# A change to a kernel

A Trainium2 kernel in raw Bass for eight cores. Each change is traced through the code before it is run; then its result is given, and at the end why.

## The inputs

From the reference program:

~~~python
kernel_name = 'mk_sandwich_d1_jaxref_1024_da26eb'
def setup_inputs(seed: int = 0):
    np.random.seed(seed)
    _w = jnp.asarray
    def _L0_attn_setup():
        import jax, jax.numpy as jnp
        import numpy as np
        import math
        EMB = 1024
        HEADS = 16
        W_STD = 0.02
        key = jax.random.key(seed)
        kx, kk, kq, kv, ku = jax.random.split(key, 5)
        b, t, e = (2, 2048, EMB)
        x = jax.random.normal(kx, (b, t, e), dtype=jnp.float32)
        Wk = jax.random.normal(kk, (e, e), dtype=jnp.float32) * W_STD
        Wq = jax.random.normal(kq, (e, e), dtype=jnp.float32) * W_STD
        lim = 1.0 / math.sqrt(e)
        Wv = jax.random.uniform(kv, (e, e), dtype=jnp.float32, minval=-lim, maxval=lim)
        Wu = jax.random.uniform(ku, (e, e), dtype=jnp.float32, minval=-lim, maxval=lim)
        bu = jnp.zeros((e,), dtype=jnp.float32)
        return {'x': x, 'Wk': Wk, 'Wq': Wq, 'Wv': Wv, 'Wu': Wu, 'bu': bu}
    _L0_attn_in = _L0_attn_setup()
    def _L0_ffn_setup():
        import jax, jax.numpy as jnp
        import numpy as np
        R = 64
        key = jax.random.key(seed)
        k1, k2, k3 = jax.random.split(key, 3)
        B, S, D_IN, D_OUT = (8, 4096, 1024, 1024)
        x = jax.random.normal(k1, (B, S, D_IN), dtype=jnp.float32)
        weight = jax.random.normal(k2, (D_OUT, D_IN), dtype=jnp.float32) * (1.0 / np.sqrt(D_IN))
        disha = jax.random.normal(k3, (R, D_OUT), dtype=jnp.float32) * 0.01
        return {'x': x, 'weight': weight, 'disha': disha}
    _L0_ffn_in = _L0_ffn_setup()
    _d = {
        "L0_attn_x": _L0_attn_in["x"],
        "L0_attn_Wk": _L0_attn_in["Wk"],
        "L0_attn_Wq": _L0_attn_in["Wq"],
        "L0_attn_Wv": _L0_attn_in["Wv"],
        "L0_attn_Wu": _L0_attn_in["Wu"],
        "L0_attn_bu": _L0_attn_in["bu"],
        "L0_ffn_weight": _L0_ffn_in["weight"],
        "L0_ffn_disha": _L0_ffn_in["disha"],
    }
    _x0 = _d["L0_attn_x"]
    _d["L0_attn_x"] = jax.random.normal(jax.random.fold_in(jax.random.key(seed), 1), (16, 2048, 1024), dtype=_x0.dtype)
    del _x0
    return _d
~~~

## The kernel

This version passes the check below. Parts that the changes do not touch are left out, as marked.

~~~python
import contextlib
import numpy as np
import ml_dtypes
import concourse.bass as bass
import concourse.mybir as mybir
from concourse.bass_utils import run_bass_kernel_spmd
F32 = mybir.dt.float32
BF16 = mybir.dt.bfloat16
AF = mybir.ActivationFunctionType
ALU = mybir.AluOpType
NB = 2
T = 2048
D = 1024
NTC = 16
NDC = 8
NFC = 8
NW = 4
NUN = NB * NW * NFC
NST = 16
NG = NUN * NST
NGL = NG - NFC * NST
NIT = NB * NTC
QR = 10
EPS = 1e-5
SCALE = 0.125
class Chain:
    def __init__(self, eng, sem):
        self.eng, self.sem, self.n = eng, sem, 0
    def tick(self, inst):
        inst.then_inc(self.sem, 1)
        self.n += 1
    def wait(self):
        self.eng.wait_ge(self.sem, self.n)
class Timetable:
    def __init__(self):
        self.order = []
        self.at = {}
        self.fill = [[] for _ in range(NG)]
        self.head = [[] for _ in range(4)]
# ... lines 40 to 43 left out
        for n in range(NG // 8 - 1):
            if n % 2 or 8 * n >= NGL:
                self.due.append((8 * n + 10, [("A", n)]))
        for tc in range(NTC):
            self.due.append((self.ln_step(tc) + 12, [("L", tc, 0), ("L", tc, 1)]))
        self.due.sort()
        for c in range(4):
            self.head[c] = [("K", 0, 0, c)]
            if c < 2:
                self.head[c] += [("Q", 0, c, 0)]
            self.head[c] += [("V", 0, 0, 2 * c), ("V", 0, 0, 2 * c + 1)]
            for g in self.head[c]:
                self.enter(g)
        for b in range(NB):
            for w in range(NW):
                self.window(b, w)
        n0 = NIT - 2
        self.tail = [("A", NG // 8 - 1), ("Y", n0, 0), ("Y", n0, 1), ("Y", n0 + 1, 0),
                     ("Y", n0 + 1, 1)]
        for g in self.tail:
            self.enter(g)
        self.services()
    def enter(self, g):
        self.at[g] = len(self.order)
        self.order.append(g)
    @staticmethod
    def step(s):
        if s < NGL:
            u, st = divmod(s, NST)
            return u, st // 8, st % 8
        sub, k = divmod(s - NGL, NST * NFC // 2)
        return NUN - NFC + k // 8, sub, k % 8
    @staticmethod
    def parts(g):
        if g[0] == "gap":
            return g[1]
        if g[0] == "K":
            return NDC - g[2]
        if g[0] == "Q":
            return g[3] + 1
        if g[0] == "A":
            return 2 if 8 * g[1] >= NGL else 4
        if g[0] in ("X", "L"):
            return 4
        return 16 if g[0] == "V" else 8
    @staticmethod
    def weight(g):
        return {"V": 0.5, "X": 0.28, "L": 0.28, "A": 0.28}.get(g[0], 1.0)
    def lay(self, groups, s0, s1):
        def attempt(rate):
            t, ends, due, out = float(s0), list(self.ends), list(self.due), []
            todo = list(groups)
            while todo or (due and due[0][0] < s1):
                if due and due[0][0] <= t:
                    now = due.pop(0)[1]
                elif todo:
                    now = [todo.pop(0)]
                else:
                    t = max(t, due[0][0])
                    continue
                for g in now:
                    if g[0] == "gap":
                        t += g[1]
                        continue
                    t = max(t, ends[-2] + 2)
                    n = self.parts(g)
                    took = max(n * self.weight(g) / rate, 1.0)
                    run = {}
                    for i in range(n):
                        run.setdefault(int(t + i * took / n), []).append(i)
                    out.append((g, run))
                    t += took
                    ends = [ends[-1], max(run)]
            return t, ends, due, out
        lo, hi = 0.5, 40.0
        for _ in range(30):
            mid = (lo + hi) / 2
            if attempt(mid)[0] > s1:
                lo = mid
            else:
                hi = mid
        _, self.ends, self.due, out = attempt(hi)
        for g, run in out:
            self.enter(g)
            for s, i in run.items():
                self.fill[s].append((g, i[0], i[-1] + 1))
            self.done[g] = max(run)
    @staticmethod
    def ln_step(tc):
        return NFC * NST * (1 + tc // 7) + 4 + 18 * (tc % 7)
    def window(self, b, w):
        wi = b * NW + w
        s0 = wi * NFC * NST
        y = [[("Y", (wi - 1) * 4 + t, h) for h in range(2)] for t in range(4)]
        x = [[("X", (wi - 1) * 4 + t, h) for h in range(2)] for t in range(4)]
        f = [[("F", (wi - 1) * 4 + t, h) for h in range(2)] for t in range(4)]
        if w == 0:
            late = [y[0], y[1] + x[0], f[0], y[2] + x[1], f[1], y[3] + x[2], f[2] + x[3],
                    [("gap", 2)] + f[3]]
            for fc in range(NFC):
                g = [("Q", b, 1, 0)] if b and fc == 0 else []
                if fc < 7:
                    g += [("K", b, fc + 1, q) for q in range(4)]
                    g += [("Q", b, 0, fc + 1), ("Q", b, 1, fc + 1)]
                p = fc // 2 + 1
                if p < 4:
                    g += [("V", b, p, 4 * (fc % 2) + i) for i in range(4)]
                if wi:
                    g += late[fc]
                lead = 5 if wi == 0 and fc == 0 else 0
                self.lay(g, s0 + fc * NST + lead, s0 + (fc + 1) * NST - 1)
        elif w < 3:
            q = [("Q", b, w + 1, fc) for fc in range(NFC)]
            self.due += [(s0 + 16 * fc - 15, [q[fc]]) for fc in range(2, NFC)]
            self.due.sort()
            self.lay([q[0], q[1]], s0, s0 + 14)
            gap = ("gap", 2)
            self.lay([*y[0], *y[1], gap, *x[0], gap, *f[0], *y[2], *x[1], gap, *f[1], *y[3], *x[2],
                      gap, *f[2], *x[3], gap, *f[3]], s0 + 15, s0 + 127)
        elif b + 1 < NB:
            gap = ("gap", 2)
            self.lay([], s0, s0 + 14)
            self.lay([*y[0], *y[1], *x[0], gap, *f[0], *y[2], *x[1], gap, *f[1], *y[3], *x[2], gap,
                      *f[2]], s0 + 15, s0 + 94)
            self.lay([*x[3]] + [("K", b + 1, 0, i) for i in range(4)] + [*f[3], ("Q", b + 1, 0, 0)]
                     + [("V", b + 1, 0, i) for i in range(8)], s0 + 94, s0 + 126)
        else:
            gap = ("gap", 2)
            n = NIT - 4
            self.lay([], s0, s0 + 14)
            yl, xl, fl = [[[(k, n + i, h) for h in range(2)] for i in range(2)] for k in "YXF"]
            self.lay([*y[0], *y[1], gap, *x[0], gap, *f[0], *y[2], *x[1], gap, *f[1], *y[3]],
                     s0 + 15, s0 + 73)
            self.lay([*x[2], gap, *f[2], *yl[0], *x[3], gap, *f[3], *yl[1], *xl[0], gap,
                      *fl[0], ("gap", 4), *xl[1], gap, *fl[1]], s0 + 74, s0 + 126)
    def services(self):
        self.dve = [[] for _ in range(NG + len(self.tail) + 1)]
# ... lines 181 to 187 left out
        def put(s, it):
            self.sp[s].append(it)
        def drain(s, upto=None, most=1):
            while chain and (most > 0 or upto in chain):
# ... lines 192 to 194 left out
                if it[0] in ("Lb", "Yb", "Ye", "Fb"):
                    self.pool[s].append(("rs", it[0], it[1]))
                if it[0] == "Fd":
                    put(min(s + 1, max(s, NG)), ("out", it[1]))
                    if it[1] + 2 < NIT:
                        put(min(s + 5, max(s, NG)), ("xo", it[1] + 2))
                elif it[0] == "Lc":
                    if it[1] + 1 < NTC:
                        put(s + 1, ("xl", it[1] + 1))
        def after(g, s):
            if g[0] == "V":
                self.dve[s].append(("ev", g))
                if g[3] == 7 and (g[2] + 2 < 4 or g[1] + 1 < NB):
                    nb, np_ = (g[1], g[2] + 2) if g[2] + 2 < 4 else (g[1] + 1, g[2] - 2)
                    self.pool[s].append(("wv", nb, np_))
            elif g[0] == "K":
                self.dve[s].append(("ev", g))
                if g[3] == 3:
                    nb, nf = (g[1], g[2] + 2) if g[2] + 2 < 8 else (g[1] + 1, g[2] - 6)
                    if nb < NB:
                        self.pool[s].append(("wk", nb, nf))
                        mask.append((s + 6, ("mk", nb, nf)))
            elif g[0] == "Q":
                self.dve[s].append(("ev", g))
                if g[2]:
                    i = self.wq_order.index((g[1], 0 if g[2] == 1 else g[2], g[3])) + 2
                    if i < len(self.wq_order):
                        self.pool[s].append(("wq", i))
                        mask.append((s + 6, ("mq", i)))
            elif g[0] == "Y":
                drain(s, ("Yc", g[1] - 1), 0)
                self.dve[s].append(("ev", g))
                chain.extend([("Ya", g[1])] if g[2] == 0 else
                             [(i, g[1]) for i in ("Yb", "Yc", "Yd", "Ye", "Yf")])
                if g[2] == 1:
                    if (g[1] + 2) // 4 == g[1] // 4 and g[1] + 2 < NIT - 2:
                        put(s + 1 if s < NG else s, ("ao", g[1] + 2))
            elif g[0] == "A":
                self.dve[s].append(("ev", g))
                u, sub, _ = self.step(8 * g[1])
                if not (8 * g[1] >= NGL and sub):
                    put(s + 1 if s < NG else s, ("ob", g[1]))
                if u % NFC == NFC - 1 and not (8 * g[1] >= NGL and sub):
                    n = u // NFC * 4 + (2 * sub if 8 * g[1] >= NGL else 0)
                    put(s + 3 if s < NG else s, ("ao", n))
                    put(s + 3 if s < NG else s, ("ao", n + 1))
            elif g[0] == "X":
                self.dve[s].append(("ev", g))
            elif g[0] == "L":
                self.dve[s].append(("ev", g))
                if g[2] == 1:
                    put(s + 1, ("ls", g[1]))
            else:
                drain(s, ("Fd", g[1] - 1), 0)
                self.dve[s].append(("ev", g))
                chain.extend([("Fa", g[1])] if g[2] == 0 else
                             [("Fb", g[1]), ("Fc", g[1]), ("Fd", g[1])])
        mask = [(0, ("mk", 0, 1)), (0, ("mq", 1)), (7, ("mk", 0, 2)), (7, ("mq", 2))]
        room = 0.0
        self.pool[0] = [("wk", 0, 2), ("wq", 2), ("wv", 0, 2)]
        for s in range(NG):
            u, st = divmod(s, NST)
            wi, fc = divmod(u, NFC)
            k = s - wi * NFC * NST
            if st % 8 == 7:
                self.dve[s].append(("norm", s // 8))
            if 8 <= s < 72 and s % 4 == 0:
                self.pool[s].append(("wu" if s < 40 else "wf", (s - 8) // 4 % 8))
            if wi == 0 and fc == 7 and st < 8:
                chain.append(("weff", st))
            if wi == 1 and k == 0:
                self.sp[s].append(("xo", 0))
                self.sp[s].append(("xo", 1))
# ... lines 268 to 292 left out
        self.rs_at = {}
        for items in self.pool:
            for it in items:
                if it[0] == "rs":
                    self.rs_at[(it[1], it[2])] = len(self.rs_at)
def build_nc():
    tt = Timetable()
    nc = bass.Bass("TRN2", target_bir_lowering=False)
    x_d = nc.dram_tensor("x", [NB, T, D], F32, kind="ExternalInput").ap()
    w_d = {k: nc.dram_tensor(k, [D, D], F32, kind="ExternalInput").ap()
           for k in ("wk", "wq", "wu", "wf")}
    w_d["wv"] = nc.dram_tensor("wv", [512, 2048], F32, kind="ExternalInput").ap()
    bu_d = nc.dram_tensor("bu", [1, D], F32, kind="ExternalInput").ap()
    disha_d = nc.dram_tensor("disha", [64, D], F32, kind="ExternalInput").ap()
    mku_d = nc.dram_tensor("mku", [128, 128], BF16, kind="ExternalInput").ap()
    mkl_d = nc.dram_tensor("mkl", [128, 128], BF16, kind="ExternalInput").ap()
    ln_d = nc.dram_tensor("ln_b", [T, D], BF16).ap()
    o_d = nc.dram_tensor("o_b", [2, D, 512], BF16).ap()
    out_d = nc.dram_tensor("out", [NB, T, D], F32, kind="ExternalOutput").ap()
    es = contextlib.ExitStack()
    def sb(name, shape, dt):
        return es.enter_context(nc.sbuf_tensor(name, shape, dt))
    def pst(name, n):
        return es.enter_context(nc.psum_tensor(name, [128, n], F32))
    def sem(name):
        return es.enter_context(nc.semaphore(name))
    kfm = sb("kfm", [128, NFC * T], BF16)
    vp = sb("vp", [128, NTC * 16 * 65], BF16)
    lnxt = sb("lnxt", [128, NDC * T], BF16)
    qf = sb("qf", [128, QR * 512], BF16)
    wut = sb("wut", [128, NDC * D], BF16)
    wft = sb("wft", [128, NDC * D], BF16)
    wkb = [sb(f"wkb{j}", [128, D], BF16) for j in range(2)]
    wqb = [sb(f"wqb{j}", [128, D], BF16) for j in range(2)]
    wvb = [sb(f"wvb{j}", [128, NDC * 256], BF16) for j in range(2)]
    pt = [sb(f"pt{j}", [128, 1024], BF16) for j in range(4)]
    ob = [sb(f"ob{j}", [128, 512], BF16) for j in range(2)]
    aot = [sb(f"aot{j}", [128, D], BF16) for j in range(2)]
    xt = [sb(f"xt{j}", [128, D], F32) for j in range(3)]
    yt = sb("yt", [128, D], F32)
    xt.append(yt)
    obt = [sb(f"obt{j}", [128, 512], BF16) for j in range(2)]
    lnt = sb("lnt", [128, D], BF16)
    ft = sb("ft", [128, D], F32)
    lnb = [sb(f"lnb{j}", [128, D], BF16) for j in range(3)]
    lnx2 = sb("lnx2", [128, D], BF16)
    bub = sb("bub", [128, D], F32)
    mku = sb("mku_s", [128, 128], BF16)
    mkl = sb("mkl_s", [128, 128], BF16)
# ... lines 342 to 344 left out
    def fam(pfx):
        t = sb(pfx, [128, 2 * 18], F32)
        return [dict(st=t[:, 18 * j:18 * j + 12], mv=t[:, 18 * j + 12:18 * j + 14],
                     mean=t[:, 18 * j + 12:18 * j + 13], var=t[:, 18 * j + 13:18 * j + 14],
                     rstd=t[:, 18 * j + 14:18 * j + 15], nb=t[:, 18 * j + 15:18 * j + 16],
                     ve=t[:, 18 * j + 16:18 * j + 17], nm=t[:, 18 * j + 17:18 * j + 18])
                for j in range(2)]
    fam1, famy, famx, famf = fam("fa"), fam("fy"), fam("fx"), fam("ff")
    psS = [pst("psS0", 1024), pst("psS1", 1024)]
    psO = [pst("psO0", 512), pst("psO1", 512)]
    psF = [pst("psF0", 512), pst("psF1", 512)]
    lnp = [lnb[0], lnb[1], lnb[2], lnx2]
    d2 = aot[0]
    ld_mask, ld_bu, ld_disha = sem("ld_mask"), sem("ld_bu"), sem("ld_disha")
    ld_wk = [sem(f"ld_wk{j}") for j in range(2)]
    ld_wq = [sem(f"ld_wq{j}") for j in range(2)]
    ld_wv = [sem(f"ld_wv{j}") for j in range(2)]
    ld_wu, ld_wf = sem("ld_wu"), sem("ld_wf")
    m_wk, m_wq, d2_rdy, weff = sem("m_wk"), sem("m_wq"), sem("d2_rdy"), sem("weff")
    ld_x = [sem(f"ld_x{j}") for j in range(4)]
    ln1_st, ln1a, ln1b = sem("ln1_st"), sem("ln1a"), sem("ln1b")
    idn_v, tr_mm, tr_ev = sem("idn_v"), sem("tr_mm"), sem("tr_ev")
    st_ln = sem("st_ln")
    ln_ld1 = sem("ln_ld1")
    ones_v = sem("ones_v")
    s_mm, p_exp, av_mm, nrm = sem("s_mm"), sem("p_exp"), sem("av_mm"), sem("nrm")
    f_mm, f_ev = sem("f_mm"), sem("f_ev")
    st_ob = [sem(f"st_ob{j}") for j in range(2)]
    ld_ao = [sem(f"ld_ao{j}") for j in range(2)]
    t_x, t_xe, t_f = sem("t_x"), sem("t_xe"), sem("t_f")
    ln2_b, o_rdy = sem("ln2_b"), sem("o_rdy")
# ... lines 376 to 380 left out
    def sync_program(e):
        def lnx_dst(tc):
            return lnxt[:].rearrange("p (dc t) -> p dc t", dc=NDC)[:, :, tc * 128:(tc + 1) * 128]
# ... lines 384 to 395 left out
        for s in range(NG + len(tt.tail) + 1):
            for it in tt.sp[s]:
                if it[0] == "ao":
# ... lines 399 to 402 left out
                    if n >= 2:
                        e.wait_ge(f_mm, tt.at[("Y", n - 2, 1)] + 1)
                    done = 64 * (wi + 1) if wi < NB * NW - 1 else 64 * (wi + 1 + t // 2)
                    e.wait_ge(st_ob[0], done)
# ... lines 407 to 410 left out
                elif it[0] == "ob":
# ... lines 412 to 415 left out
                    q0, nq = (2 * sub, 2) if 8 * n >= NGL else (0, 4)
                    e.wait_ge(f_ev, tt.at[("A", n)] + 1)
                    if fc == 0 and wi >= 2:
                        e.wait_ge(f_mm, tt.at[("Y", (wi - 2) * 4 + 3, 1)] + 1)
                    e.dma_start(o_d[wi % 2, fc * 128:(fc + 1) * 128, q0 * 128:(q0 + nq) * 128],
                                obt[k % 2][:, 0:nq * 128]).then_inc(st_ob[k % 2], 16)
# ... lines 422 to 426 left out
                elif it[0] == "ls":
                    tc = it[1]
                    e.wait_ge(f_ev, tt.at[("L", tc, 1)] + 1)
                    e.dma_start(ln_d[tc * 128:(tc + 1) * 128, :], lnt[:]).then_inc(st_ln, 16)
                elif it[0] == "xo":
                    n = it[1]
                    if n < 2:
                        e.wait_ge(ln1a, NTC)
                    else:
                        e.wait_ge(st_out[n % 2], 16 * (n // 2))
                    e.dma_start(xt[n % 2][:], x_d[n // NTC, (n % NTC) * 128:(n % NTC + 1) * 128, :]
                                ).then_inc(ld_x[n % 2], 16)
                elif it[0] == "xl":
                    tc = it[1]
                    if tc == 0:
                        e.wait_ge(ln1a, NTC)
                    else:
                        e.wait_ge(ln1b, tc)
                    e.dma_start(xt[2][:], x_d[1, tc * 128:(tc + 1) * 128, :]).then_inc(ld_x[2], 16)
                else:
                    tc = it[1]
                    e.wait_ge(st_ln, 16 * (tc + 1))
                    if tc == 0:
                        e.wait_ge(f_mm, tt.at[("Q", 0, 3, 7)] + 1)
                    e.dma_start(lnx_dst(tc), ln_d[tc * 128:(tc + 1) * 128, :]
                                .rearrange("p (dc t) -> p dc t", dc=NDC)).then_inc(ln_ld1, 16)
        for j in range(2):
            e.wait_ge(st_out[j], 16 * NIT // 2)
    def pe_program(e):
        def s_step(s):
# ... lines 457 to 459 left out
            if u == 0 and sub == 0:
                e.wait_ge(f_ev, max(tt.at[("Q", 0, 0, 0)], tt.at[("K", 0, 0, (2 * j + 1) // 4)]) + 1)
            elif sub == 0 and j == 0:
                e.wait_ge(f_ev, max(tt.at[("Q", b, w, fc)], tt.at[("K", b, fc, 3)]) + 1)
            if s >= 2:
                e.wait_ge(p_exp, s - 1)
# ... lines 466 to 475 left out
        def av_step(s):
            u, sub, j = tt.step(s)
            b, w, fc = u // 32, (u // 8) % 4, u % 8
            n = s // 8
            ps, p = psO[n % 2], pt[s % 4]
            if s == 0:
                e.wait_ge(ones_v, 1)
            if j == 0 and n >= 2:
                e.wait_ge(nrm, n - 1)
            if u == 0 and sub == 0:
                e.wait_ge(f_ev, tt.at[("V", 0, 0, j)] + 1)
            elif sub == 0 and j == 0 and w == 0 and fc % 2 == 0:
                e.wait_ge(f_ev, tt.at[("V", b, fc // 2, 7)] + 1)
            e.wait_ge(p_exp, s + 1)
            for i in range(2):
                kc = 2 * j + i
                for h in range(2):
                    for qb in range(2):
                        v0 = (kc * 16 + fc * 2 + h) * 65
                        c0 = (h * 2 + qb) * 66
                        m = e.matmul(ps[:, c0:c0 + 65],
                                     p[:, h * 512 + i * 256 + qb * 128:
                                       h * 512 + i * 256 + (qb + 1) * 128],
                                     vp[:, v0:v0 + 65],
                                     start=(kc == 0 and h == 0 and qb == 0), stop=(kc == NTC - 1),
                                     skip_group_check=True)
            m.then_inc(av_mm, 1)
        def ln_wait(b, c):
            if b == 0:
                e.wait_ge(tr_ev, 8 * (c + 1))
            else:
                e.wait_ge(ln_ld1, 64 * (c + 1))
        def group(g, lo, hi):
            gi = tt.at[g]
            ps = psF[gi % 2]
            if lo == 0 and gi >= 2:
                e.wait_ge(f_ev, gi - 1)
            if g[0] == "K":
                _, b, fc, q = g
                if lo == 0:
                    e.wait_ge(m_wk, b * NFC + fc + 1)
                    if fc == 0:
                        ln_wait(b, q)
                for i in range(lo, hi):
                    dc = fc + i
# ... lines 521 to 523 left out
            elif g[0] == "Q":
                _, b, w, fc = g
                qi = tt.wq_order.index((b, 0 if w == 1 else w, fc))
                if lo == 0:
                    e.wait_ge(m_wq, qi + 1)
                    if fc == 0 and w < 2:
                        ln_wait(b, w)
                for i in range(lo, hi):
                    m = e.matmul(ps[:, :], wqb[qi % 2][:, i * 128:(i + 1) * 128],
                                 lnxt[:, i * T + w * 512:i * T + (w + 1) * 512],
                                 start=(i == 0), stop=(i == fc))
            elif g[0] == "V":
                _, b, p, tp = g
                if lo == 0:
                    e.wait_ge(ld_wv[p % 2], 16 * (b * 2 + p // 2 + 1))
                    if p == 0:
                        ln_wait(b, tp // 2)
                for i in range(lo, hi):
                    k, dc = divmod(i, NDC)
                    t0 = dc * T + (2 * tp + k) * 128
                    m = e.matmul(ps[:, k * 256:(k + 1) * 256], lnxt[:, t0:t0 + 128],
                                 wvb[p % 2][:, dc * 256:(dc + 1) * 256],
                                 start=(i == 0), stop=(dc == NDC - 1), skip_group_check=True)
            elif g[0] == "A":
                n = g[1]
                u, sub, _ = tt.step(8 * n)
                q0 = 2 * sub if 8 * n >= NGL else 0
                e.wait_ge(nrm, n + 1)
                for i in range(lo, hi):
                    m = e.matmul(ps[:, i * 128:(i + 1) * 128],
                                 ob[u % 2][:, (q0 + i) * 128:(q0 + i + 1) * 128], idn[:],
                                 start=(i == 0), stop=True, skip_group_check=True)
            elif g[0] in ("X", "L"):
                _, n, half = g
                src = lnb[2] if g[0] == "X" else lnb[n % 2]
                if lo == 0:
                    e.wait_ge(ln2_b if g[0] == "X" else ln1b, n + 1)
                for i in range(lo, hi):
                    dc = 4 * half + i
                    m = e.matmul(ps[:, i * 128:(i + 1) * 128], src[:, dc * 128:(dc + 1) * 128],
                                 idn[:], start=(i == 0), stop=True, skip_group_check=True)
            elif g[0] == "Y":
                _, n, half = g
                src, q0 = aot[n % 2], 0
                if n >= NIT - 2:
                    src, q0 = wvb[0], (n % 2) * D
                    if lo == 0:
                        e.wait_ge(f_ev, tt.at[("A", NG // 8 - 1)] + 1)
                elif lo == 0:
                    e.wait_ge(ld_ao[n % 2], 16 * (n // 2 + 1))
                    e.wait_ge(ld_wu, 128)
                for i in range(lo, hi):
                    m = e.matmul(ps[:, :], src[:, q0 + i * 128:q0 + (i + 1) * 128],
                                 wut[:, i * D + half * 512:i * D + (half + 1) * 512],
                                 start=(i == 0), stop=(i == NDC - 1))
            else:
                _, n, half = g
                if lo == 0:
                    e.wait_ge(f_ev, tt.at[("X", n, 1)] + 1)
                    e.wait_ge(weff, 8)
                for i in range(lo, hi):
# ... lines 585 to 587 left out
            if hi == tt.parts(g):
                m.then_inc(f_mm, 1)
        def turn(tc):
            for h in range(2):
# ... lines 592 to 606 left out
        for i, g in enumerate(first):
# ... lines 608 to 610 left out
            if i in (4, 8):
                s_step(i // 2 - 2)
                s_step(i // 2 - 1)
        e.wait_ge(tr_ev, 2 * NTC)
        def paired(s):
            return s // (NFC * NST) % NW == 0
# ... lines 617 to 651 left out
    def act_program(e):
        def normalise(tc):
            e.wait_ge(ln1_st, tc + 1)
            if tc >= 4:
                e.wait_ge(tr_mm, 2 * (tc - 3))
            f = fam1[tc % 2]
            e.activation(lnp[tc % 4][:], xt[tc % 4][:], AF.Identity, bias=f["nb"],
                         scale=f["rstd"]).then_inc(ln1a, 1)
        def turned(tc):
            for h in range(2):
                e.wait_ge(tr_mm, 2 * tc + h + 1)
                dst = lnxt[:].rearrange("p (dc t) -> p dc t", dc=NDC)
                e.activation(dst[:, 4 * h:4 * h + 4, tc * 128:(tc + 1) * 128],
                             psO[h][:, :].rearrange("p (dc t) -> p dc t", dc=4), AF.Copy
                             ).then_inc(tr_ev, 1)
        def exp(s):
            e.wait_ge(s_mm, s + 1)
            if s >= 4:
                e.wait_ge(av_mm, s - 3)
            e.activation(pt[s % 4][:, :], psS[s % 2][:, :], AF.Exp, scale=SCALE
                         ).then_inc(p_exp, 1)
# ... lines 673 to 687 left out
    def dve_program(e):
        own = Chain(e, dve_own)
        def stats(f, src):
            e.bn_stats(f["st"][:, 0:6], src[:, 0:512])
            own.tick(e.bn_stats(f["st"][:, 6:12], src[:, 512:1024]))
        def moments(f):
            own.wait()
            own.tick(e.bn_aggr(f["mv"], f["st"]))
            own.wait()
            e.tensor_scalar(f["ve"], f["var"], EPS, None, ALU.add).then_inc(v_rdy, 1)
        def evict(g):
            gi = tt.at[g]
            ps = psF[gi % 2]
            e.wait_ge(f_mm, gi + 1)
            if g[0] == "K":
                _, b, fc, q = g
                if b:
                    e.wait_ge(s_mm, ((b * NW - 1) * NFC + fc + 1) * NST)
                op = e.tensor_copy(kfm[:, fc * T + q * 512:fc * T + (q + 1) * 512], ps[:, :])
            elif g[0] == "Q":
                _, b, w, fc = g
                u = (b * NW + w) * NFC + fc
                if u >= QR:
                    e.wait_ge(s_mm, (u - QR + 1) * NST)
                op = e.tensor_copy(qf[:, (u % QR) * 512:(u % QR + 1) * 512], ps[:, :])
            elif g[0] == "V":
                _, b, p, tp = g
                if b:
                    e.wait_ge(av_mm, ((b * NW - 1) * NFC + 2 * p + 2) * NST)
                op = e.tensor_copy(
                    vp[:].rearrange("p (tc g c) -> p tc g c", tc=NTC, g=16)
                    [:, 2 * tp:2 * tp + 2, 4 * p:4 * p + 4, 0:64],
                    ps[:, :].rearrange("p (tc g c) -> p tc g c", tc=2, g=4))
            elif g[0] == "A":
                k = a_order.index(g[1])
                w = 128 * tt.parts(g)
                u, sub, _ = tt.step(8 * g[1])
                if 8 * g[1] >= NGL and sub:
                    fc = u % NFC
                    op = e.tensor_copy(wvb[0][:].rearrange("p (t c) -> p t c", t=2)
                                       [:, :, fc * 128:(fc + 1) * 128],
                                       ps[:, 0:w].rearrange("p (t c) -> p t c", t=2))
                else:
                    if k >= 2:
                        e.wait_ge(st_ob[k % 2], 16 * (k // 2))
                    op = e.tensor_copy(obt[k % 2][:, 0:w], ps[:, 0:w])
            elif g[0] == "X":
                _, n, h = g
                if n and h == 0:
                    e.wait_ge(f_mm, tt.at[("F", n - 1, 1)] + 1)
                elif n == 0 and h == 0:
                    e.wait_ge(tr_mm, 2 * NTC)
                op = e.tensor_copy(lnx2[:, h * 512:(h + 1) * 512], ps[:, :])
            elif g[0] == "L":
# ... lines 742 to 745 left out
            elif g[0] == "Y":
# ... lines 747 to 749 left out
                elif h == 0:
                    e.wait_ge(ln1a, NTC)
                op = e.tensor_tensor(yt[:, h * 512:(h + 1) * 512], ps[:, :],
                                     bub[:, h * 512:(h + 1) * 512], ALU.add)
            else:
# ... lines 755 to 757 left out
                op = e.tensor_copy(ft[:, h * 512:(h + 1) * 512], ps[:, :])
            op.then_inc(f_ev, 1)
        def norm(n):
            u, sub, _ = tt.step(8 * n)
            ps, j = psO[n % 2], n % 2
            o4 = ps[:, 0:264].rearrange("p (h qb c) -> p h qb c", h=2, qb=2)
            e.wait_ge(av_mm, (n + 1) * 8)
            own.tick(e.reciprocal(rct[j][:].rearrange("p (h qb) -> p h qb", h=2),
                                  o4[:, :, :, 64]))
            own.wait()
            if 8 * n >= NGL:
                if n - 2 >= NGL // 8:
                    e.wait_ge(f_mm, tt.at[("A", n - 2)] + 1)
                else:
                    e.wait_ge(f_mm, tt.at[("A", 2 * (u - 2) + 1)] + 1)
            elif u >= 2 and sub == 0:
                e.wait_ge(f_mm, tt.at[("A", 2 * (u - 2) + 1)] + 1)
            e.tensor_tensor(ob[u % 2][:, sub * 256:(sub + 1) * 256].rearrange(
                                "p (qb h s) -> p h qb s", qb=2, h=2),
# ... lines 777 to 779 left out
        def mask_wk(b, fc):
            n = b * NFC + fc
            e.wait_ge(ld_wk[n % 2], 16 * (n // 2 + 1))
            e.tensor_mul(wkb[n % 2][:, 0:128], wkb[n % 2][:, 0:128], mkl[:]).then_inc(m_wk, 1)
        def mask_wq(i):
            fc = tt.wq_order[i][2]
            e.wait_ge(ld_wq[i % 2], 16 * (i // 2 + 1))
            c = wqb[i % 2][:, fc * 128:(fc + 1) * 128]
            e.tensor_mul(c, c, mku[:]).then_inc(m_wq, 1)
        def ln1_head(tc):
            f = fam1[tc % 2]
            e.wait_ge(ld_x[tc % 4], 16 * (tc // 4 + 1))
            if tc >= 2:
                e.wait_ge(ln1a, tc - 1)
            stats(f, xt[tc % 4])
            moments(f)
            e.tensor_scalar(f["nm"], f["mean"], -1.0, None, ALU.mult).then_inc(v_rdy, 1)
# ... lines 797 to 815 left out
        for s in range(NG + len(tt.tail) + 1):
            for it in tt.dve[s]:
# ... lines 818 to 832 left out
                elif it[0] == "La":
                    tc = it[1]
                    e.wait_ge(ld_x[2], 64 + 16 * (tc + 1))
                    if tc == 0:
                        e.wait_ge(ln1a, NTC)
                    e.bn_stats(fam1[tc % 2]["st"][:, 0:6], xt[2][:, 0:512])
                elif it[0] == "Lb":
# ... lines 840 to 842 left out
                elif it[0] == "Lc":
# ... lines 844 to 846 left out
                    if tc < 2:
                        e.wait_ge(tr_mm, 2 * NTC)
                    else:
                        e.wait_ge(f_mm, tt.at[("L", tc - 2, 1)] + 1)
                    e.tensor_scalar(lnb[tc % 2][:], xt[2][:], f["mean"], f["rstd"],
                                    ALU.subtract, ALU.mult).then_inc(ln1b, 1)
                elif it[0] == "Ya":
                    n = it[1]
                    e.wait_ge(f_ev, tt.at[("Y", n, 0)] + 1)
                    e.bn_stats(famy[n % 2]["st"][:, 0:6], yt[:, 0:512])
                elif it[0] == "Yb":
                    n = it[1]
                    f = famy[n % 2]
                    e.wait_ge(f_ev, tt.at[("Y", n, 1)] + 1)
                    own.tick(e.bn_stats(f["st"][:, 6:12], yt[:, 512:1024]))
                    moments(f)
# ... lines 863 to 866 left out
                    e.tensor_scalar(f["nb"], f["mean"], f["rstd"], -1.0, ALU.mult, ALU.mult)
# ... lines 868 to 879 left out
                elif it[0] == "Yf":
# ... lines 881 to 885 left out
                    elif n:
                        e.wait_ge(f_mm, tt.at[("X", n - 1, 1)] + 1)
                    else:
                        e.wait_ge(tr_mm, 2 * NTC)
                    e.tensor_scalar(lnb[2][:], xt[n % 2][:], f["mean"], f["rstd"],
                                    ALU.subtract, ALU.mult).then_inc(ln2_b, 1)
# ... lines 892 to 901 left out
                    own.tick(e.tensor_scalar(f["nb"], f["mean"], f["rstd"],
                                             famy[n % 2]["nb"], ALU.mult, ALU.subtract))
                    own.wait()
                    own.tick(e.tensor_scalar(x[:], x[:], f["nb"], None, ALU.subtract))
# ... lines 906 to 908 left out
                elif it[0] == "Fa":
                    n = it[1]
                    e.wait_ge(f_ev, tt.at[("F", n, 0)] + 1)
                    e.bn_stats(famf[n % 2]["st"][:, 0:6], ft[:, 0:512])
                elif it[0] == "Fb":
                    n = it[1]
                    f = famf[n % 2]
                    e.wait_ge(f_ev, tt.at[("F", n, 1)] + 1)
                    own.tick(e.bn_stats(f["st"][:, 6:12], ft[:, 512:1024]))
                    moments(f)
# ... lines 919 to 922 left out
                    own.tick(e.tensor_scalar(f["nb"], f["mean"], f["rstd"],
                                             famy[n % 2]["nb"], ALU.mult, ALU.subtract))
                    own.wait()
                    own.tick(e.tensor_scalar(x[:], x[:], f["nb"], None, ALU.subtract))
# ... lines 927 to 932 left out
    def pool_program(e):
        def load_wk(b, fc):
            n = b * NFC + fc
            if n >= 2:
                pb, pf = divmod(n - 2, NFC)
                e.wait_ge(f_mm, tt.at[("K", pb, pf, 3)] + 1)
            e.dma_start(wkb[n % 2][:, 0:(NDC - fc) * 128],
                        w_d["wk"][fc * 128:(fc + 1) * 128, fc * 128:D]).then_inc(ld_wk[n % 2], 16)
        def load_wq(i):
            fc = tt.wq_order[i][2]
            if i >= 2:
                pb, pw, pf = tt.wq_order[i - 2]
                e.wait_ge(f_mm, tt.at[("Q", pb, 1 if pw == 0 else pw, pf)] + 1)
            e.dma_start(wqb[i % 2][:, 0:(fc + 1) * 128],
                        w_d["wq"][fc * 128:(fc + 1) * 128, 0:(fc + 1) * 128]
                        ).then_inc(ld_wq[i % 2], 16)
        def load_wv(b, p):
            n = b * 4 + p
            if n >= 2:
                e.wait_ge(f_mm, tt.at[("V", (n - 2) // 4, (n - 2) % 4, 7)] + 1)
            e.dma_start(wvb[n % 2][:], w_d["wv"][p * 128:(p + 1) * 128, :]
                        ).then_inc(ld_wv[n % 2], 16)
        own = Chain(e, pool_own)
        own.tick(e.memset(mhalf[:], -0.5))
        own.wait()
        for tc in range(NTC):
            f = fam1[tc % 2]
            e.wait_ge(v_rdy, 2 * tc + 2)
            if tc >= 2:
                e.wait_ge(ln1a, tc - 1)
            own.tick(e.tensor_tensor(f["rstd"], f["ve"], mhalf[:], ALU.pow))
            own.wait()
            e.tensor_tensor(f["nb"], f["nm"], f["rstd"], ALU.mult).then_inc(ln1_st, 1)
            if tc in (1, 9):
                load_wk(0, tc // 8)
                load_wq(tc // 8)
            if tc in (3, 11):
                load_wv(0, tc // 8)
        for s in range(NG + len(tt.tail) + 1):
            for it in tt.pool[s]:
                if it[0] == "wk":
                    load_wk(it[1], it[2])
                elif it[0] == "wq":
                    load_wq(it[1])
                elif it[0] == "wv":
                    load_wv(it[1], it[2])
                elif it[0] in ("wu", "wf"):
                    k, i = it
# ... lines 981 to 984 left out
                else:
                    k = tt.rs_at[(it[1], it[2])]
                    f = {"Lb": fam1, "Yb": famy, "Ye": famx, "Fb": famf, "Ta": famf}[it[1]][it[2] % 2]
                    e.wait_ge(v_rdy, 2 * NTC + k + 1)
                    e.tensor_tensor(f["rstd"], f["ve"], mhalf[:], ALU.pow).then_inc(r_rdy, 1)
    with es, nc.Block() as block:
# ... lines 991 to 994 left out
        block.sync(sync_program)
    return nc
_NC_CACHE = None
def kernel(L0_attn_x, L0_attn_Wk, L0_attn_Wq, L0_attn_Wv, L0_attn_Wu,
           L0_attn_bu, L0_ffn_weight, L0_ffn_disha):
    global _NC_CACHE
    x = np.ascontiguousarray(np.asarray(L0_attn_x, dtype=np.float32))
    wk = np.asarray(L0_attn_Wk, dtype=np.float32).reshape(8, 128, 8, 128)
    wk = np.ascontiguousarray(wk.transpose(0, 3, 2, 1)).reshape(D, D)
    wq = np.asarray(L0_attn_Wq, dtype=np.float32).reshape(8, 128, 8, 128)
    wq = np.ascontiguousarray(wq.transpose(0, 3, 2, 1)).reshape(D, D)
    wv = np.asarray(L0_attn_Wv, dtype=np.float32).reshape(4, 256, 8, 128)
    wv = np.ascontiguousarray(wv.transpose(0, 3, 2, 1)).reshape(512, 2048)
    wu = np.ascontiguousarray(np.asarray(L0_attn_Wu, dtype=np.float32).T)
    bu = np.ascontiguousarray(np.asarray(L0_attn_bu, dtype=np.float32)).reshape(1, D)
    wf = np.ascontiguousarray(np.asarray(L0_ffn_weight, dtype=np.float32).T)
    dh = np.ascontiguousarray(np.asarray(L0_ffn_disha, dtype=np.float32))
    mku = np.triu(np.ones((128, 128), dtype=np.float32)).astype(ml_dtypes.bfloat16)
    mkl = np.tril(np.ones((128, 128), dtype=np.float32)).astype(ml_dtypes.bfloat16)
    if _NC_CACHE is None:
        _NC_CACHE = build_nc()
    nc = _NC_CACHE
# ... lines 1017 to 1026 left out
~~~

## The check

Each version is built for the chip and then run in the instruction-level simulator with its race detector on. The run must end, and the outputs must be finite and agree with the reference within bounds. A version can fail by a data race, a semaphore race, a deadlock, NaN or inf, wrong values, a read of memory that it has not written, or a refusal by the build. The simulator fills memory that was never written with NaN and refuses most reads of bytes that still belong to an earlier tile.

## Change 1, to the kernel above

~~~diff
--- before.py
+++ after.py
@@ -21,6 +21,7 @@
 NGL = NG - NFC * NST
 NIT = NB * NTC
 QR = 10
+NVH = 14
 EPS = 1e-5
 SCALE = 0.125
 class Chain:
@@ -51,7 +52,7 @@
             self.head[c] = [("K", 0, 0, c)]
             if c < 2:
                 self.head[c] += [("Q", 0, c, 0)]
-            self.head[c] += [("V", 0, 0, 2 * c), ("V", 0, 0, 2 * c + 1)]
+            self.head[c] += [("V", 0, 0, 4 * c + i) for i in range(4) if 4 * c + i < NVH]
             for g in self.head[c]:
                 self.enter(g)
         for b in range(NB):
@@ -85,10 +86,10 @@
             return 2 if 8 * g[1] >= NGL else 4
         if g[0] in ("X", "L"):
             return 4
-        return 16 if g[0] == "V" else 8
+        return 8
     @staticmethod
     def weight(g):
-        return {"V": 0.5, "X": 0.28, "L": 0.28, "A": 0.28}.get(g[0], 1.0)
+        return {"X": 0.28, "L": 0.28, "A": 0.28}.get(g[0], 1.0)
     def lay(self, groups, s0, s1):
         def attempt(rate):
             t, ends, due, out = float(s0), list(self.ends), list(self.due), []
@@ -142,15 +143,16 @@
                     [("gap", 2)] + f[3]]
             for fc in range(NFC):
                 g = [("Q", b, 1, 0)] if b and fc == 0 else []
+                if wi == 0 and fc == 0:
+                    g += [("V", 0, 0, tc) for tc in range(NVH, NTC)]
                 if fc < 7:
                     g += [("K", b, fc + 1, q) for q in range(4)]
                     g += [("Q", b, 0, fc + 1), ("Q", b, 1, fc + 1)]
-                p = fc // 2 + 1
-                if p < 4:
-                    g += [("V", b, p, 4 * (fc % 2) + i) for i in range(4)]
+                if 1 <= fc < 4:
+                    g += [("V", b, 1, tc) for tc in range(NTC) if tc * 3 // NTC == fc - 1]
                 if wi:
                     g += late[fc]
-                lead = 5 if wi == 0 and fc == 0 else 0
+                lead = 2 if wi == 0 and fc == 0 else 0
                 self.lay(g, s0 + fc * NST + lead, s0 + (fc + 1) * NST - 1)
         elif w < 3:
             q = [("Q", b, w + 1, fc) for fc in range(NFC)]
@@ -163,10 +165,11 @@
         elif b + 1 < NB:
             gap = ("gap", 2)
             self.lay([], s0, s0 + 14)
-            self.lay([*y[0], *y[1], *x[0], gap, *f[0], *y[2], *x[1], gap, *f[1], *y[3], *x[2], gap,
-                      *f[2]], s0 + 15, s0 + 94)
-            self.lay([*x[3]] + [("K", b + 1, 0, i) for i in range(4)] + [*f[3], ("Q", b + 1, 0, 0)]
-                     + [("V", b + 1, 0, i) for i in range(8)], s0 + 94, s0 + 126)
+            self.lay([*y[0], *y[1], gap, *x[0], gap, *f[0], *y[2], *x[1]], s0 + 14, s0 + 62)
+            v = [("V", b + 1, 0, tc) for tc in range(NTC)]
+            k = [("K", b + 1, 0, q) for q in range(4)]
+            self.lay([*v[0:3], *f[1], *v[3:5], *y[3], *v[5:7], *x[2], *k[0:2], *f[2], *x[3], *v[7:12],
+                      *k[2:4], *f[3], *v[12:16], ("Q", b + 1, 0, 0)], s0 + 65, s0 + 126)
         else:
             gap = ("gap", 2)
             n = NIT - 4
@@ -204,9 +207,8 @@
         def after(g, s):
             if g[0] == "V":
                 self.dve[s].append(("ev", g))
-                if g[3] == 7 and (g[2] + 2 < 4 or g[1] + 1 < NB):
-                    nb, np_ = (g[1], g[2] + 2) if g[2] + 2 < 4 else (g[1] + 1, g[2] - 2)
-                    self.pool[s].append(("wv", nb, np_))
+                if g[3] == NTC - 1 and (g[2] == 0 or g[1] + 1 < NB):
+                    self.pool[s].append(("wv", g[1] + g[2], 1 - g[2]))
             elif g[0] == "K":
                 self.dve[s].append(("ev", g))
                 if g[3] == 3:
@@ -251,7 +253,7 @@
                              [("Fb", g[1]), ("Fc", g[1]), ("Fd", g[1])])
         mask = [(0, ("mk", 0, 1)), (0, ("mq", 1)), (7, ("mk", 0, 2)), (7, ("mq", 2))]
         room = 0.0
-        self.pool[0] = [("wk", 0, 2), ("wq", 2), ("wv", 0, 2)]
+        self.pool[0] = [("wk", 0, 2), ("wq", 2)]
         for s in range(NG):
             u, st = divmod(s, NST)
             wi, fc = divmod(u, NFC)
@@ -301,7 +303,7 @@
     x_d = nc.dram_tensor("x", [NB, T, D], F32, kind="ExternalInput").ap()
     w_d = {k: nc.dram_tensor(k, [D, D], F32, kind="ExternalInput").ap()
            for k in ("wk", "wq", "wu", "wf")}
-    w_d["wv"] = nc.dram_tensor("wv", [512, 2048], F32, kind="ExternalInput").ap()
+    w_d["wv"] = nc.dram_tensor("wv", [256, 4096], F32, kind="ExternalInput").ap()
     bu_d = nc.dram_tensor("bu", [1, D], F32, kind="ExternalInput").ap()
     disha_d = nc.dram_tensor("disha", [64, D], F32, kind="ExternalInput").ap()
     mku_d = nc.dram_tensor("mku", [128, 128], BF16, kind="ExternalInput").ap()
@@ -324,7 +326,7 @@
     wft = sb("wft", [128, NDC * D], BF16)
     wkb = [sb(f"wkb{j}", [128, D], BF16) for j in range(2)]
     wqb = [sb(f"wqb{j}", [128, D], BF16) for j in range(2)]
-    wvb = [sb(f"wvb{j}", [128, NDC * 256], BF16) for j in range(2)]
+    wvb = sb("wvb", [128, NDC * 512], BF16)
     pt = [sb(f"pt{j}", [128, 1024], BF16) for j in range(4)]
     ob = [sb(f"ob{j}", [128, 512], BF16) for j in range(2)]
     aot = [sb(f"aot{j}", [128, D], BF16) for j in range(2)]
@@ -358,7 +360,7 @@
     ld_mask, ld_bu, ld_disha = sem("ld_mask"), sem("ld_bu"), sem("ld_disha")
     ld_wk = [sem(f"ld_wk{j}") for j in range(2)]
     ld_wq = [sem(f"ld_wq{j}") for j in range(2)]
-    ld_wv = [sem(f"ld_wv{j}") for j in range(2)]
+    ld_wv = sem("ld_wv")
     ld_wu, ld_wf = sem("ld_wu"), sem("ld_wf")
     m_wk, m_wq, d2_rdy, weff = sem("m_wk"), sem("m_wq"), sem("d2_rdy"), sem("weff")
     ld_x = [sem(f"ld_x{j}") for j in range(4)]
@@ -483,9 +485,9 @@
             if j == 0 and n >= 2:
                 e.wait_ge(nrm, n - 1)
             if u == 0 and sub == 0:
-                e.wait_ge(f_ev, tt.at[("V", 0, 0, j)] + 1)
-            elif sub == 0 and j == 0 and w == 0 and fc % 2 == 0:
-                e.wait_ge(f_ev, tt.at[("V", b, fc // 2, 7)] + 1)
+                e.wait_ge(f_ev, tt.at[("V", 0, 0, 2 * j + 1)] + 1)
+            elif sub == 0 and j == 0 and w == 0 and fc % 4 == 0:
+                e.wait_ge(f_ev, tt.at[("V", b, fc // 4, NTC - 1)] + 1)
             e.wait_ge(p_exp, s + 1)
             for i in range(2):
                 kc = 2 * j + i
@@ -533,17 +535,14 @@
                                  lnxt[:, i * T + w * 512:i * T + (w + 1) * 512],
                                  start=(i == 0), stop=(i == fc))
             elif g[0] == "V":
-                _, b, p, tp = g
+                _, b, p, tc = g
                 if lo == 0:
-                    e.wait_ge(ld_wv[p % 2], 16 * (b * 2 + p // 2 + 1))
+                    e.wait_ge(ld_wv, 32 * (b * 2 + p + 1))
                     if p == 0:
-                        ln_wait(b, tp // 2)
+                        ln_wait(b, tc // 4)
                 for i in range(lo, hi):
-                    k, dc = divmod(i, NDC)
-                    t0 = dc * T + (2 * tp + k) * 128
-                    m = e.matmul(ps[:, k * 256:(k + 1) * 256], lnxt[:, t0:t0 + 128],
-                                 wvb[p % 2][:, dc * 256:(dc + 1) * 256],
-                                 start=(i == 0), stop=(dc == NDC - 1), skip_group_check=True)
+                    m = e.matmul(ps[:, :], lnxt[:, i * T + tc * 128:i * T + (tc + 1) * 128],
+                                 wvb[:, i * 512:(i + 1) * 512], start=(i == 0), stop=(i == NDC - 1))
             elif g[0] == "A":
                 n = g[1]
                 u, sub, _ = tt.step(8 * n)
@@ -566,7 +565,7 @@
                 _, n, half = g
                 src, q0 = aot[n % 2], 0
                 if n >= NIT - 2:
-                    src, q0 = wvb[0], (n % 2) * D
+                    src, q0 = wvb, (n % 2) * D
                     if lo == 0:
                         e.wait_ge(f_ev, tt.at[("A", NG // 8 - 1)] + 1)
                 elif lo == 0:
@@ -711,20 +710,20 @@
                     e.wait_ge(s_mm, (u - QR + 1) * NST)
                 op = e.tensor_copy(qf[:, (u % QR) * 512:(u % QR + 1) * 512], ps[:, :])
             elif g[0] == "V":
-                _, b, p, tp = g
+                _, b, p, tc = g
                 if b:
-                    e.wait_ge(av_mm, ((b * NW - 1) * NFC + 2 * p + 2) * NST)
+                    e.wait_ge(av_mm, ((b * NW - 1) * NFC + 4 * p + 4) * NST)
                 op = e.tensor_copy(
                     vp[:].rearrange("p (tc g c) -> p tc g c", tc=NTC, g=16)
-                    [:, 2 * tp:2 * tp + 2, 4 * p:4 * p + 4, 0:64],
-                    ps[:, :].rearrange("p (tc g c) -> p tc g c", tc=2, g=4))
+                    [:, tc, 8 * p:8 * p + 8, 0:64],
+                    ps[:, :].rearrange("p (g c) -> p g c", g=8))
             elif g[0] == "A":
                 k = a_order.index(g[1])
                 w = 128 * tt.parts(g)
                 u, sub, _ = tt.step(8 * g[1])
                 if 8 * g[1] >= NGL and sub:
                     fc = u % NFC
-                    op = e.tensor_copy(wvb[0][:].rearrange("p (t c) -> p t c", t=2)
+                    op = e.tensor_copy(wvb[:, 0:2 * D].rearrange("p (t c) -> p t c", t=2)
                                        [:, :, fc * 128:(fc + 1) * 128],
                                        ps[:, 0:w].rearrange("p (t c) -> p t c", t=2))
                 else:
@@ -947,11 +946,13 @@
                         w_d["wq"][fc * 128:(fc + 1) * 128, 0:(fc + 1) * 128]
                         ).then_inc(ld_wq[i % 2], 16)
         def load_wv(b, p):
-            n = b * 4 + p
-            if n >= 2:
-                e.wait_ge(f_mm, tt.at[("V", (n - 2) // 4, (n - 2) % 4, 7)] + 1)
-            e.dma_start(wvb[n % 2][:], w_d["wv"][p * 128:(p + 1) * 128, :]
-                        ).then_inc(ld_wv[n % 2], 16)
+            n = b * 2 + p
+            if n:
+                e.wait_ge(f_mm, tt.at[("V", (n - 1) // 2, (n - 1) % 2, NTC - 1)] + 1)
+            for k in range(2):
+                e.dma_start(wvb[:, k * 2048:(k + 1) * 2048],
+                            w_d["wv"][p * 128:(p + 1) * 128, k * 2048:(k + 1) * 2048]
+                            ).then_inc(ld_wv, 16)
         own = Chain(e, pool_own)
         own.tick(e.memset(mhalf[:], -0.5))
         own.wait()
@@ -966,8 +967,8 @@
             if tc in (1, 9):
                 load_wk(0, tc // 8)
                 load_wq(tc // 8)
-            if tc in (3, 11):
-                load_wv(0, tc // 8)
+            if tc == 3:
+                load_wv(0, 0)
         for s in range(NG + len(tt.tail) + 1):
             for it in tt.pool[s]:
                 if it[0] == "wk":
@@ -1003,8 +1004,8 @@
     wk = np.ascontiguousarray(wk.transpose(0, 3, 2, 1)).reshape(D, D)
     wq = np.asarray(L0_attn_Wq, dtype=np.float32).reshape(8, 128, 8, 128)
     wq = np.ascontiguousarray(wq.transpose(0, 3, 2, 1)).reshape(D, D)
-    wv = np.asarray(L0_attn_Wv, dtype=np.float32).reshape(4, 256, 8, 128)
-    wv = np.ascontiguousarray(wv.transpose(0, 3, 2, 1)).reshape(512, 2048)
+    wv = np.asarray(L0_attn_Wv, dtype=np.float32).reshape(2, 512, 8, 128)
+    wv = np.ascontiguousarray(wv.transpose(0, 3, 2, 1)).reshape(256, 4096)
     wu = np.ascontiguousarray(np.asarray(L0_attn_Wu, dtype=np.float32).T)
     bu = np.ascontiguousarray(np.asarray(L0_attn_bu, dtype=np.float32)).reshape(1, D)
     wf = np.ascontiguousarray(np.asarray(L0_ffn_weight, dtype=np.float32).T)
~~~

### Trace

1. Hunks in order.
 - `NVH = 14` is added, and `head[c]` gets V groups 4c..4c+3 below 14.
 - `parts` gives 8 for V, weight 1.0.
 - `window`: V(0,0,14..15) lead fc 0 of window 0, V(b,1,·) goes to fc 1..3, lead drops 5 to 2, and the b=0, w=3 window is relaid.
 - `after` and `pool[0]` change the wv reload trigger.
 - `wv` DRAM becomes [256, 4096], `wvb` one [128, 4096] tile, `ld_wv` one semaphore.
 - `av_step` waits, V matmuls (512 columns), V eviction, the tail use of `wvb`, `load_wv` and host packing follow.

2. Space and layout. The old `wvb` was 2 × 2048 bf16 per partition and the new one is 4096, so the sum is unchanged. Host reshape (2,512,8,128) with transpose (0,3,2,1) gives row p·128+in, column dc·512+out. The matmul reads `wvb[:, i * 512:(i + 1) * 512]`, which is block dc=i. Each half DMA carries four dc blocks. The load casts fp32 to bf16 on the Pool queue, where the Trainium skill's DMA page places casts.

3. V matmul and eviction shapes. The output is 512 fp32, one whole bank of `psF[gi % 2]`, with start at i=0 and stop at i=7. A single group owns the bank, so the skill's PSUM warning about two open groups in one bank does not bite. Eviction writes `[:, tc, 8 * p:8 * p + 8, 0:64]`, i.e. [128,8,64], from the same shape. Heads 8p..8p+7 are units fc 4p..4p+3, matching `av_step`'s `fc*2+h`.

4. Can two DMAs on one semaphore pass a wait early? Load n=2b+p adds 32, and V waits `32 * (b * 2 + p + 1)`: 32, 64, 96, 128. The total 32(n+1) requires both halves of load n, because load n+1 is issued only after `f_mm` of V(...,15), which itself followed the wait. No partial count from a later load can fill it.

5. Reload chain. V(0,0,15) gives ("wv",0,1); V(0,1,15) gives ("wv",1,0); V(1,0,15) gives ("wv",1,1); V(1,1,15) gives none. Each of the four loads occurs once, the first at tc==3. Removing ("wv",0,2) from `pool[0]` fits, as no p=2 exists.

6. Head order: K0=0, Q0=1, V 2..5, K1=6, Q1=7, V 8..11, K2=12, V 13..16, K3=17, V 18,19. At i=8 the PE issues s_step(2), which needs K(0,0,1), at 6: already issued. At i=4 s_step(0) needs 0 and 1. Where the transposes sit, and where ACT runs exp(0) among its copies, is left out in `turn` and `act_program`; the printed lines show no cycle.

7. Does V15 come before av_step(7), which now waits on V(0,0,15)? The fc 0 lay covers 2..15: two V of 8, four K of 7, two Q of 2. Rate 4 fits: V14 in steps 2–3, V15 in 4–5, K from 6, Q at 13 and 14. V15 completes at step 5, while `norm` 0 enters DVE at step 7, so the eviction precedes the norm that needs av_step(7). av_step(5) needs V11 and (6) needs V13, both in the head.

8. p=1 in fc 1..3: tc 0..5, 6..10, 11..15, all sixteen. av at fc 4 waits V(b,1,15), laid before step s0+64. For b=1 fc 0 the wait is V(1,0,15), laid in the previous window.

9. Do the intervals hold the extra groups? For b=1, fc=1: K 4, Q 2, V 6, y1 2, x0 2, and one due A: 17 groups of at least one step, while the lay has 15 steps (528..543). The search never satisfies `attempt(mid)[0] > s1` as false, so the rate stays 40 and groups run to about step 544. Is order broken? fc=2 begins with `t = max(t, ends[-2] + 2)`, about 545, so the carried `ends` keep groups monotone. K and Q come first in the list (about 528..534), so units starting at 544 find them. fc=3 holds 16 and overshoots by about one; its V precede y2 and x1, hence V(1,1,15) ends before 576. The overshoot costs spacing only.

10. vp reuse. V(1,0,tc) eviction waits av_mm ≥ (24+4)·16 = 448, the last reader of heads 0..7 in batch 0. The groups start at 384+65 = 449. Norm 55 at DVE step 447 already waits for 448, so no new cycle arises. For p=1 the wait is 512, and those groups start at 528.

11. Relaid window. The L groups of tile 15 are due at 418, inside the 398..446 lay. V(1,0,0..2) need `ln_ld1` ≥ 64, V4 needs 128, K3 and V12 need 256. The steps at which SP issues those transposed loads are in left-out lines of `services`; the loads wait only on `st_ln` and Q(0,3,7), from window 2. K3, the old early demand for all tiles, now comes later than before.

12. Y/X/F chain there. y0,y1,x0,f0,y2,x1 keep the old order with an added gap. In the second lay, 33 groups plus about four A fit 61 steps at about 4.3 parts a step. Between y3 and x3 lie v5–6, x2, k0–1 and f2, about 14 steps for Yb..Yf(3). x2 needs Yf(2), whose y2 ended by 446. Part of `drain` is left out, but these distances are no shorter than before.

13. Tail. A evictions write `wvb[:, 0:2 * D]`, read by Y(30) at 0 and Y(31) at D. V(1,1,15) is an earlier PE group, and `e.wait_ge(f_mm, gi + 1)` orders it, since the Trainium skill says matmuls complete in program order. Y waits on the last A eviction.

14. Remaining waits. The Q ring: Q(1,1,2) is u=42, needing s_mm 528 at about step 533. lnxt's first overwrite waits Q(0,3,7), issued after every batch-0 V group. Both close.

15. Weighing. The riskiest new access is the single `wvb` overwritten by load n while V groups read it; `e.wait_ge(f_mm, tt.at[("V", (n - 1) // 2, (n - 1) % 2, NTC - 1)] + 1)` closes it. The main doubt is a deadlock in the lengthened head, where lines are left out. The forecast is a pass.

Verdict before the run: it passes the check (chance of passing: 77 in 100).

### Result

The version passed the check. It also gave the right result on a Trainium2 chip.

## Why change 1 passed

A near version failed with a data race:

~~~text
RaceCondition: Single-core race (core 0)
READ(wvb) without proper synchronization with prior op WRITE(wvb) that updates ld_wv to 80, but this READ only waited on ld_wv >= 64. The prior op is SDMA packets on SWDGE queue 0 (qPoolDynamic) engines 0,1,2,3,4,5,6,7,8,9,10,11,12,13,14,15 (#20 on engine 0).
Prior Instruction I-25408 :  PL DMACopy out=[dt.bfloat16@wvb_set:[[4096, 128], [1, 2048]]] in=[dt.float32@wv_set:[[4096, 128], [1, 2048]]] queue=qPoolDynamic mode=Copy oob_is_err=True cce_op=AluOpType.bypass single_packet=False ant_dge_precooked=False  update:S[ld_wv]+=16
[cut]
~~~

From that version to this one:

~~~diff
--- before.py
+++ after.py
@@ -150,5 +150,5 @@
                     g += [("Q", b, 0, fc + 1), ("Q", b, 1, fc + 1)]
                 if 1 <= fc < 4:
-                    g += [("V", b, 1, tc) for tc in range(NTC) if tc % 3 == fc - 1]
+                    g += [("V", b, 1, tc) for tc in range(NTC) if tc * 3 // NTC == fc - 1]
                 if wi:
                     g += late[fc]
~~~

All sixteen V groups of a half now read one `wvb`, and the next load overwrites it after a single wait: `e.wait_ge(f_mm, tt.at[("V", (n - 1) // 2, (n - 1) % 2, NTC - 1)] + 1)`. By the code, this protects the readers only if tile 15 is the last V group of its half on the PE. The line that makes it so for p=1 is `tc * 3 // NTC == fc - 1`: tiles 0..5, 6..10 and 11..15 go to fc 1, 2 and 3. The p=0 lists also end with 15.

The near version used `tc % 3 == fc - 1`. That put 0, 3, 6, 9, 12, 15 in fc 1, so ten groups still followed tile 15. Finishing V(0,1,15) released load n=2, whose first half raises `ld_wv` from 64 to 80. The message shows exactly this: a write that updates `ld_wv` to 80, against a read that waited for 64, the p=1, b=0 value of `32 * (b * 2 + p + 1)`. The printed part of the message does not name the reading instruction; it is likely a V(0,1,tc) matmul of fc 2 or 3. The Trainium skill says matmuls complete in program order, so the count reached at tile 15 covers every group issued before it.

The trace in hindsight. The forecast was right. Step 15 decided it by naming the single `wvb` and the `f_mm` wait of `load_wv`. Step 8 listed "tc 0..5, 6..10, 11..15, all sixteen" and step 4 the 32-count chain, yet no step said that tile 15 must be the last V group of its half, the condition the near version broke. No step that the result turns on is false. Step 10 is loose in one place: 528 is where that lay starts, and by step 9's own count the K and Q groups fill about 528..534, so the p=1 V groups of b=1 start at about 535, which only helps the wait for 512. Step 6's finding of no cycle rested partly on left-out lines of `turn` and `act_program`, and step 11 on left-out lines of `services`; step 12 left part of `drain` open and asserted "no shorter than before" without working out the old distances. The result settles those doubts, the deadlock in the lengthened head included, for this version.

To carry over. When buffers are merged and a reload waits on one named reader, list the groups in issue order and check that the named one is the last reader of the old contents, for every half and batch.
